# A change to a kernel

A Trainium2 kernel in Tile for eight cores. Each change is traced through the code before it is run; then its result is given, and at the end why.

## The reference

~~~python
import numpy as np
import jax
import jax.numpy as jnp
def _softmax(x, axis=-1):
    return jax.nn.softmax(x, axis=axis)
def _gelu(x):
    return jax.nn.gelu(x, approximate=True)
def _silu(x):
    return jax.nn.silu(x)
def _sigmoid(x):
    return jax.nn.sigmoid(x)
def _layernorm(x, axis=-1, eps=1e-05):
    m = jnp.mean(x, axis=axis, keepdims=True)
    v = jnp.var(x, axis=axis, keepdims=True)
    return (x - m) / jnp.sqrt(v + eps)
def _scatter_add(tgt, idx, src, axis=0):
    return tgt.at[idx].add(src)
def _segment_sum(src, seg, n):
    return jax.ops.segment_sum(src, seg, n)
kernel_name = 'mk_seq_postln_d1_jaxref_r2_3c4de4'
def setup_float32(seed: int=0):
    np.random.seed(seed)
    _w = jnp.asarray
    def _L0_attn_setup():
        import jax, jax.numpy as jnp
        import numpy as np
        B, S, D_IN, D_H = (8, 1024, 512, 512)
        LR = 0.01
        key = jax.random.key(0)
        ks = jax.random.split(key, 6)
        return {'in_seq': jax.random.normal(ks[0], (B, S, D_IN), jnp.float32), 'theta_K': jax.random.normal(ks[1], (D_H, D_IN), jnp.float32) * 0.02, 'theta_V': jax.random.normal(ks[2], (D_H, D_IN), jnp.float32) * 0.02, 'theta_Q': jax.random.normal(ks[3], (D_H, D_IN), jnp.float32) * 0.02, 'W0': jax.random.normal(ks[4], (D_H, D_H), jnp.float32) * 0.02, 'b0': jnp.zeros((D_H,), jnp.float32)}
    _L0_attn_in = _L0_attn_setup()
    def _L0_ffn_setup():
        import jax, jax.numpy as jnp
        import numpy as np
        E = 8
        K = 2
        key = jax.random.key(0)
        ks = jax.random.split(key, 8)
        B, T, d = (4, 1024, 512)
        h = 4 * d // E
        s = 0.02
        X = jax.random.normal(ks[0], (B, T, d), jnp.float32)
        routing_W = jax.random.normal(ks[1], (E, d), jnp.float32) * s
        expert_bias = jnp.zeros((E,), jnp.float32)
        sW1 = jax.random.normal(ks[2], (d, h), jnp.float32) * s
        sb1 = jnp.zeros((h,), jnp.float32)
        sW2 = jax.random.normal(ks[3], (h, d), jnp.float32) * s
        sb2 = jnp.zeros((d,), jnp.float32)
        rW1 = jax.random.normal(ks[4], (E, d, h), jnp.float32) * s
        rb1 = jnp.zeros((E, h), jnp.float32)
        rW2 = jax.random.normal(ks[5], (E, h, d), jnp.float32) * s
        rb2 = jnp.zeros((E, d), jnp.float32)
        return dict(X=X, routing_W=routing_W, expert_bias=expert_bias, sW1=sW1, sb1=sb1, sW2=sW2, sb2=sb2, rW1=rW1, rb1=rb1, rW2=rW2, rb2=rb2)
    _L0_ffn_in = _L0_ffn_setup()
    _d = {'L0_attn_in_seq': _L0_attn_in['in_seq'], 'L0_attn_theta_K': _L0_attn_in['theta_K'], 'L0_attn_theta_V': _L0_attn_in['theta_V'], 'L0_attn_theta_Q': _L0_attn_in['theta_Q'], 'L0_attn_W0': _L0_attn_in['W0'], 'L0_attn_b0': _L0_attn_in['b0'], 'L0_ffn_routing_W': _L0_ffn_in['routing_W'], 'L0_ffn_expert_bias': _L0_ffn_in['expert_bias'], 'L0_ffn_sW1': _L0_ffn_in['sW1'], 'L0_ffn_sb1': _L0_ffn_in['sb1'], 'L0_ffn_sW2': _L0_ffn_in['sW2'], 'L0_ffn_sb2': _L0_ffn_in['sb2'], 'L0_ffn_rW1': _L0_ffn_in['rW1'], 'L0_ffn_rb1': _L0_ffn_in['rb1'], 'L0_ffn_rW2': _L0_ffn_in['rW2'], 'L0_ffn_rb2': _L0_ffn_in['rb2']}
    _x0 = _d['L0_attn_in_seq']
    _d['L0_attn_in_seq'] = jax.random.normal(jax.random.fold_in(jax.random.key(0), 1), (2, 4096, 512), dtype=_x0.dtype)
    del _x0
    return _d
def reference_float32(L0_attn_in_seq, L0_attn_theta_K, L0_attn_theta_V, L0_attn_theta_Q, L0_attn_W0, L0_attn_b0, L0_ffn_routing_W, L0_ffn_expert_bias, L0_ffn_sW1, L0_ffn_sb1, L0_ffn_sW2, L0_ffn_sb2, L0_ffn_rW1, L0_ffn_rb1, L0_ffn_rW2, L0_ffn_rb2):
    def _L0_attn_ref(in_seq, theta_K, theta_V, theta_Q, W0, b0):
        import jax, jax.numpy as jnp
        import numpy as np
        B, S, D_IN, D_H = (8, 1024, 512, 512)
        LR = 0.01
        d_h = W0.shape[0]
        K = jnp.einsum('bsd,ed->bse', in_seq, theta_K)
        V = jnp.einsum('bsd,ed->bse', in_seq, theta_V)
        Q = jnp.einsum('bsd,ed->bse', in_seq, theta_Q)
        def step(carry, kvq):
            W, b = carry
            k, v, q = kvq
            pred = W @ k + b
            g = 2.0 / d_h * (pred - v)
            W = W - LR * jnp.outer(g, k)
            b = b - LR * g
            out = W @ q + b
            return ((W, b), out)
        def run_seq(k_s, v_s, q_s):
            _, ys = jax.lax.scan(step, (W0, b0), (k_s, v_s, q_s))
            return ys
        return jax.vmap(run_seq)(K, V, Q)
    def _L0_ffn_ref(X, routing_W, expert_bias, sW1, sb1, sW2, sb2, rW1, rb1, rW2, rb2):
        import jax, jax.numpy as jnp
        import numpy as np
        E = 8
        K = 2
        B, T, d = X.shape
        shared = jax.nn.silu(X @ sW1 + sb1) @ sW2 + sb2
        logits = jnp.einsum('btd,ed->bte', X, routing_W) + expert_bias
        activation = jnp.sqrt(jax.nn.softplus(logits))
        top_vals, top_idx = jax.lax.top_k(activation, K)
        combine = jnp.sum(jax.nn.one_hot(top_idx, E, dtype=X.dtype) * top_vals[..., None], axis=-2)
        Xf = X.reshape(-1, d)
        cf = combine.reshape(-1, E)
        hdn = jax.nn.silu(jnp.einsum('nd,edh->enh', Xf, rW1) + rb1[:, None, :])
        y = jnp.einsum('enh,ehd->end', hdn, rW2) + rb2[:, None, :]
        routed = jnp.einsum('ne,end->nd', cf, y).reshape(B, T, d)
        return shared + routed
    x = L0_attn_in_seq
    x = _layernorm(x + _L0_attn_ref(x, L0_attn_theta_K, L0_attn_theta_V, L0_attn_theta_Q, L0_attn_W0, L0_attn_b0), axis=-1)
    x = _layernorm(x + _L0_ffn_ref(x, L0_ffn_routing_W, L0_ffn_expert_bias, L0_ffn_sW1, L0_ffn_sb1, L0_ffn_sW2, L0_ffn_sb2, L0_ffn_rW1, L0_ffn_rb1, L0_ffn_rW2, L0_ffn_rb2), axis=-1)
    return x
_drawn_inputs = setup_float32
def setup_float32(seed=0):
    import zlib
    import numpy as np
    out = dict(_drawn_inputs(seed))
    spreads = {'L0_attn_b0': (0.0, 0.1),
     'L0_ffn_expert_bias': (0.0, 0.1),
     'L0_ffn_sb1': (0.0, 0.506),
     'L0_ffn_sb2': (0.0, 0.1),
     'L0_ffn_rb1': (0.0, 0.324),
     'L0_ffn_rb2': (0.0, 0.1)}
    factors = {'L0_attn_theta_K': 3.154, 'L0_attn_theta_V': 3.217}
    for name, (base, spread) in spreads.items():
        noise = np.random.default_rng([zlib.crc32(name.encode()), seed]).standard_normal(out[name].shape)
        drawn = base * np.exp(spread * noise) if base else spread * noise
        out[name] = jnp.asarray(drawn.astype(out[name].dtype))
    for name, factor in factors.items():
        out[name] = (out[name] * factor).astype(out[name].dtype)
    return out
def setup_inputs():
    return {k: jnp.asarray(v).astype(jnp.bfloat16) for k, v in setup_float32(0).items()}
def reference(**inputs):
    out = reference_float32(**{k: v.astype(jnp.float32) for k, v in inputs.items()})
    return jax.tree.map(lambda v: v.astype(jnp.bfloat16), out)
~~~

## The kernel

This version passes the check below. Lines that stand in the diff are not repeated here, as marked.

~~~python
import concourse.bass as bass
import concourse.tile as tile
from concourse import mybir
from concourse.libnrt import PhysicalAddress, get_dma_mask_from_physical, logical_to_physical_core_id
BF = mybir.dt.bfloat16
F32 = mybir.dt.float32
U32 = mybir.dt.uint32
ALU = mybir.AluOpType
ACT = mybir.ActivationFunctionType
P = 128
NB = 8
T = NB * P
D = 512
KC = 4
H = 256
E = 8
BETA = 0.01 * 2.0 / D
EPS = 1e-5
GROUPS = [list(range(8))]
SF = KC * 513 + 8
AF = 2 * KC * P + P
def input_shard_spec():
    seg = ("core_b", "hbm")
    return {
        "L0_attn_in_seq": ("core_a", seg, None),
        "L0_attn_theta_V": (seg, None),
        "L0_attn_W0": (seg, None),
        "L0_attn_b0": (seg,),
    }
NARM = 512
def _target(arm, rank):
    lg = arm.logical - arm.logical % 8 + rank
    ph = logical_to_physical_core_id(lg, arm.node_id_4, trn_type="TRN2")
    return ph, PhysicalAddress.from_phys(ph, node_id=arm.node_id_4)
def _engines(arm, ph):
    return [e for e in range(16) if get_dma_mask_from_physical(arm.pa.phys, ph) >> e & 1]
def _mask(engines):
    return sum(1 << e for e in engines)
def kernel(tc, ins, outs):
    nc = tc.nc
# ... lines 41 to 53 stand in the diff
                nc.scalar.activation(dst, src, ACT.Copy, scale=scale, bias=bias or 0.0)
        else:
            if scale is None:
                nc.vector.tensor_copy(dst, src)
            elif bias is None:
# ... lines 59 to 71 stand in the diff
        W1 = const.tile([P, 9, KC, H], BF, name="W1")
        W2 = const.tile([P, 9, 2, D], BF, name="W2")
        b1 = const.tile([P, 18], F32, name="b1")
        b2 = const.tile([16, D], BF, name="b2")
        rWT = const.tile([P, KC, E], BF, name="rWT")
        eb = const.tile([1, E], BF, name="eb")
        ident = const.tile([P, P], BF, name="ident")
        ones = const.tile([P, P], BF, name="ones")
        sAll = const.tile([P, 4, SF], BF, name="sAll")
        rcv = const.tile([P, 4, AF], BF, name="rcv")
        cc = es.enter_context(tc.collective(
            replica_groups=GROUPS, sems=2 + NPIECE,
            shared_outs=[sAll[:], rcv[:]] + [r[:, :, :, :] for r in res_out]))
        def to_group(dst_of, src_of, sem):
            for arm in tc.SwitchCoreId([mybir.EngineType.Pool], n=NARM):
                rank = arm.logical % 8
                for c in range(4):
                    ph, pa = _target(arm, rank - rank % 4 + c)
                    cc.remote_dma(dst_of(rank % 4), src_of(c), remote_sem=sem, pid=pa.pnc, routing_id=pa.rid,
                                  dma_engine_mask=_mask(_engines(arm, ph)))
        wk = es.enter_context(tc.tile_pool(name="wk", bufs=2))
        at = tc.tile_pool(name="attn", bufs=1)
        ap_ = at.__enter__()
        thK = ap_.tile([P, KC, D], BF, name="thK")
        thQ = ap_.tile([P, KC, D], BF, name="thQ")
        thV = ap_.tile([P, D], BF, name="thV")
        W0 = ap_.tile([P, D], BF, name="W0")
        b0 = ap_.tile([1, P], BF, name="b0")
        nhalf = const.tile([P, 1], F32, name="nhalf")
        nc.gpsimd.memset(nhalf[:], -0.5)
        xv = x_in[0].rearrange("(n p) d -> p n d", p=P)
        def ld_x(eng, i):
            eng.dma_start(out=xh[:, i, 0:D], in_=xv[:, i, :])
        ld_x(nc.sync, 0)
        nc.scalar.dma_start(out=thK[:], in_=ins["L0_attn_theta_K"][:, :].rearrange("(c p) d -> p c d", p=P))
        for i in range(1, NB):
            ld_x(nc.sync, i)
        nc.scalar.dma_start(out=W0[:], in_=ins["L0_attn_W0"][:, :])
        nc.scalar.dma_start(out=thV[:], in_=ins["L0_attn_theta_V"][:, :])
        nc.scalar.dma_start(out=b0[:], in_=ins["L0_attn_b0"][None, :])
        nc.sync.dma_start(out=thQ[:], in_=ins["L0_attn_theta_Q"][:, :].rearrange("(c p) d -> p c d", p=P))
        nc.sync.dma_start(out=W1[:, 0:8], in_=ins["L0_ffn_rW1"][:, :, :].rearrange("e (c p) h -> p e c h", p=P))
        nc.sync.dma_start(out=W1[:, 8], in_=ins["L0_ffn_sW1"][:, :].rearrange("(c p) h -> p c h", p=P))
        nc.sync.dma_start(out=W2[:, 0:8], in_=ins["L0_ffn_rW2"][:, :, :].rearrange("e (c p) d -> p e c d", p=P))
        nc.sync.dma_start(out=W2[:, 8], in_=ins["L0_ffn_sW2"][:, :].rearrange("(c p) d -> p c d", p=P))
        nc.sync.dma_start(out=b2[0:8, :], in_=ins["L0_ffn_rb2"][:, :])
        nc.sync.dma_start(out=b2[8:9, :], in_=ins["L0_ffn_sb2"][None, :])
        nc.sync.dma_start(out=eb[:], in_=ins["L0_ffn_expert_bias"][None, :])
        nc.gpsimd.memset(ones[:], 1.0)
# ... lines 121 to 131 stand in the diff
        def transpose_to(dst, srcs):
# ... lines 133 to 147 stand in the diff
            for m in range(KC):
                a = pst()
                for k in range(KC):
# ... lines 151 to 206 stand in the diff
            TT2 = inv.tile([P, NB, P], BF, name="TT2", tag="TT")
            for h in range(2):
                js = range(4 * h, 4 * h + 4)
# ... lines 210 to 247 stand in the diff
            for (c0, c1) in halves:
# ... lines 249 to 255 stand in the diff
                mm(a[:, c:c + 1], lhsT=Kh[:, i, c * P:(c + 1) * P], rhs=Zx[:, i, D:D + 1], start=(i == 0), stop=(i == NB - 1))
        for i in range(NB):
            mm(a[:, 4:5], lhsT=ones[:], rhs=Zx[:, i, D:D + 1], start=(i == 0), stop=(i == NB - 1))
# ... lines 259 to 329 stand in the diff
            nc.vector.bn_stats(stt[:], y)
            nc.vector.bn_aggr(mv[:, 0:2], stt[:])
            nc.vector.tensor_scalar(mv[:, 1:2], mv[:, 1:2], EPS, None, op0=ALU.add)
            nc.gpsimd.tensor_tensor(mv[:, 2:3], mv[:, 1:2], nhalf[:, 0:1], op=ALU.pow)
# ... lines 334 to 341 stand in the diff
            tb = slice(i * P, (i + 1) * P)
# ... lines 343 to 352 stand in the diff
        for i in range(NB):
            attn_out(i)
            if i >= 2:
                attn_T(i - 2)
        b1r = wk.tile([18, P], BF, name="b1r", bufs=1)
        nc.sync.dma_start(out=b1r[0:16, :], in_=ins["L0_ffn_rb1"][:, :].rearrange("e (c p) -> (e c) p", p=P))
        nc.sync.dma_start(out=b1r[16:18, :], in_=ins["L0_ffn_sb1"][:].rearrange("(c p) -> c p", p=P))
        rWr = wk.tile([E, D], BF, name="rWr", bufs=1)
        nc.sync.dma_start(out=rWr[:], in_=ins["L0_ffn_routing_W"][:, :])
        t = pst((P, 18), BF)
        nc.tensor.transpose(t[:], b1r[:], ident[0:18, 0:18])
        nc.vector.tensor_copy(b1[:], t[:])
        t = pst((P, KC, E), BF)
        for k in range(KC):
            nc.tensor.transpose(t[:, k, :], rWr[:, k * P:(k + 1) * P], ident[0:E, 0:E])
        nc.vector.tensor_copy(rWT[:], t[:])
        inv_p.__exit__(None, None, None)
        at.__exit__(None, None, None)
        fp = es.enter_context(tc.tile_pool(name="ffn", bufs=1))
        gate = fp.tile([P, NB, E], F32, name="gate")
        mask = fp.tile([P, NB, E], F32, name="mask")
        cmb = fp.tile([P, NB, 16], BF, name="cmb")
        cT = fp.tile([16, T], BF, name="cT")
        cbc = fp.tile([P, E, T], BF, name="cbc")
        res = fp.tile([P, NB, D], BF, name="res")
        iota8 = fp.tile([P, E], F32, name="iota8")
        nc.gpsimd.iota(iota8[:], pattern=[[1, E]], base=0, channel_multiplier=0, allow_small_or_imprecise_dtypes=True)
        nc.gpsimd.memset(cmb[:], 0.0)
        nc.gpsimd.memset(cmb[:, :, 8:9], 1.0)
        hs = [fp.tile([P, 18, 512], BF, name="hs%d" % n) for n in range(2)]
        def gate_h(n, e, m):
            q = 2 * e + m
            nc.vector.tensor_tensor(hs[n][:, q, :], hs[n][:, q, :], cbc[:, e, n * 512:(n + 1) * 512], op=ALU.mult)
        def ffn1(n, e, gated=True):
            for m in range(2):
                a = pst()
                for k in range(KC):
                    mm(a[:], lhsT=W1[:, e, k, m * P:(m + 1) * P], rhs=x2T[:, k, n * 512:(n + 1) * 512],
                       start=(k == 0), stop=(k == KC - 1))
                q = 2 * e + m
                nc.scalar.activation(hs[n][:, q, :], a[:], ACT.Silu, bias=b1[:, q:q + 1])
                if e < 8 and gated:
                    gate_h(n, e, m)
        def routing(blocks):
            i0, i1 = blocks[0], blocks[-1] + 1
            a = pst((P, len(blocks), E))
            for i in blocks:
                tb = slice(i * P, (i + 1) * P)
                for k in range(KC):
                    mm(a[:, i - i0, :], lhsT=x2T[:, k, tb], rhs=rWT[:, k, :], start=(k == 0), stop=False)
                mm(a[:, i - i0, :], lhsT=ones[0:1, :], rhs=eb[:], start=False, stop=True)
            nc.vector.tensor_copy(L[:, i0:i1, :], a[:])
            for i in blocks:
                m8 = wk.tile([P, 8], F32, name="m8", tag="m8")
                i8 = wk.tile([P, 8], U32, name="i8", tag="i8")
                f8 = wk.tile([P, 8], F32, name="f8", tag="f8")
                nc.vector.max(m8[:], L[:, i, :])
                nc.vector.max_index(i8[:], m8[:], L[:, i, :])
                nc.vector.tensor_copy(f8[:], i8[:])
                nc.vector.tensor_scalar(mask[:, i, :], iota8[:], f8[:, 0:1], None, op0=ALU.is_equal)
                nc.vector.scalar_tensor_tensor(out=mask[:, i, :], in0=iota8[:], scalar=f8[:, 1:2], in1=mask[:, i, :],
                                               op0=ALU.is_equal, op1=ALU.add)
        def combine_T():
            for h in range(2):
                t = pst((16, 4, P), BF)
                for q in range(4):
                    nc.tensor.transpose(t[:, q, :], cmb[:, 4 * h + q, :], ident[:])
                nc.vector.tensor_copy(cT[:, h * 512:(h + 1) * 512], t[:].rearrange("p a b -> p (a b)"))
            cdr = nc.dram_tensor("cdr", [E, T], BF)
            for h in range(2):
                nc.sync.dma_start(out=cdr[:, h * 512:(h + 1) * 512], in_=cT[0:E, h * 512:(h + 1) * 512])
                nc.sync.dma_start(out=cbc[:, :, h * 512:(h + 1) * 512],
                                  in_=cdr[:, h * 512:(h + 1) * 512].partition_broadcast(P))
        ov = out[:, :, :].rearrange("b s d -> (b s) d").rearrange("(r n p) d -> r n p d", r=8, p=P)
# ... lines 427 to 433 stand in the diff
                    cc.wait_inc(sem, 3 * 16 + 4 * 8, acquire=[res_out[q][:, :, :, :]])
                    nc.sync.dma_start(out=ov[1:8, q * BP:(q + 1) * BP], in_=res_out[q][:, :, :, :])
                else:
                    ph, pa = _target(arm, 0)
                    cc.remote_dma(res_out[q][rank - 1].rearrange("n p d -> p n d"), src, remote_sem=sem,
                                  pid=pa.pnc, routing_id=pa.rid, dma_engine_mask=_mask(_engines(arm, ph)))
        def ffn2(i):
            n = i // 4
            a = pst()
            o = (i - 4 * n) * P
            for q in [16, 17] + list(range(16)):
                mm(a[:], lhsT=hs[n][:, q, o:o + P], rhs=W2[:, q // 2, q % 2, :], start=(q == 16), stop=False)
            mm(a[:], lhsT=cT[0:9, i * P:(i + 1) * P], rhs=b2[0:9, :], start=False, stop=True)
            y = wk.tile([P, D], F32, name="y", tag="y", bufs=3)
            nc.vector.tensor_tensor(y[:], a[:], x2[:, i, :], op=ALU.add)
            layernorm(res[:, i, :], y[:])
        routing([0, 1, 2, 3])
        attn_T(6)
        ffn1(0, 8)
        attn_T(7)
        routing([4, 5, 6, 7])
        nc.scalar.activation(gate[:], L[:], ACT.Softplus)
        nc.scalar.activation(gate[:], gate[:], ACT.Sqrt)
        nc.vector.tensor_tensor(cmb[:, :, 0:8], gate[:], mask[:], op=ALU.mult)
        ffn1(0, 0, False)
        ffn1(0, 1, False)
        combine_T()
        for e in range(2):
            for m in range(2):
                gate_h(0, e, m)
        for e in range(2, 8):
            ffn1(0, e)
        ffn1(1, 8)
        for i in range(4):
            ffn2(i)
            if i % BP == BP - 1:
                send(i // BP)
        for e in range(8):
            ffn1(1, e)
        for i in range(4, 8):
            ffn2(i)
            if i % BP == BP - 1:
                send(i // BP)
        man.close()
~~~

## The check

Each version is built for the chip and then run in the instruction-level simulator with its race detector on. The run must end, and the outputs must be finite and agree with the reference within bounds. A version can fail by a data race, a semaphore race, a deadlock, NaN or inf, wrong values, a read of memory that it has not written, or a refusal by the build. The simulator fills memory that was never written with NaN and refuses most reads of bytes that still belong to an earlier tile. Tile gives a tile its slot at its first write; tiles of one tag take their slots in the order in which the code first writes them, while other ready work may be reordered; a deadlock over slots is found when the kernel is built.

## Change 1, to the kernel above

~~~diff
--- before.py
+++ after.py
@@ -41,13 +41,17 @@
     out = outs[0]
     mm = nc.tensor.matmul
     x_in = ins["L0_attn_in_seq"]
-    NPIECE = 4
+    NPIECE = 8
     BP = NB // NPIECE
     res_out = [nc.dram_tensor("res_all%d" % q, [7, BP, P, D], BF) for q in range(NPIECE)]
-    flip = [0]
-    def evac(dst, src, scale=None, bias=None):
-        flip[0] ^= 1
-        if flip[0]:
+    import contextlib
+    from collections import deque
+    load = {"A": 0.0, "D": 0.0}
+    def evac(dst, src, scale=None, bias=None, eng=None, us=0.5):
+        if eng is None:
+            eng = "A" if load["A"] <= load["D"] else "D"
+        load[eng] += us * (1.0 if eng == "A" else 1.3)
+        if eng == "A":
             if scale is None:
                 nc.scalar.copy(dst, src)
             else:
@@ -59,13 +63,43 @@
                 nc.vector.tensor_scalar(dst, src, scale, None, op0=ALU.mult)
             else:
                 nc.vector.tensor_scalar(dst, src, scale, bias, op0=ALU.mult, op1=ALU.add)
-    import contextlib
+    class Filler:
+        def __init__(self):
+            self.q = deque()
+        def add(self, name, gen):
+            self.q.append((name, gen))
+        def run(self, us):
+            while self.q and us > 0:
+                try:
+                    us -= next(self.q[0][1])
+                except StopIteration:
+                    self.q.popleft()
+        def need(self, name):
+            while any(n == name for n, _ in self.q):
+                self.run(0.01)
+        def settle(self):
+            if self.q:
+                for _ in self.q[0][1]:
+                    pass
+                self.q.popleft()
+        def drain(self):
+            while self.q:
+                self.run(1.0)
+    fill = Filler()
     es = contextlib.ExitStack()
     with es:
         const = es.enter_context(tc.tile_pool(name="const", bufs=1))
-        ps = es.enter_context(tc.tile_pool(name="ps", bufs=8, space=bass.MemoryType.PSUM))
+        ps = es.enter_context(tc.tile_pool(name="ps", bufs=5, space=bass.MemoryType.PSUM))
+        fil_p = tc.tile_pool(name="psf", bufs=3, space=bass.MemoryType.PSUM)
+        psf = [fil_p.__enter__()]
+        man = es.enter_context(contextlib.ExitStack())
+        man.enter_context(tc.manual_schedule(engines={mybir.EngineType.PE}))
         def pst(shape=(P, 512), dt=F32):
             return ps.tile(list(shape), dt, name="acc", tag="acc")
+        def psfill(shape=(P, 512), dt=F32):
+            if psf[0] is None:
+                return pst(shape, dt)
+            return psf[0].tile(list(shape), dt, name="fil", tag="fil")
         xh = const.tile([P, NB, D + 1], BF, name="xh")
         x2 = const.tile([P, NB, D], BF, name="x2")
         x2T = const.tile([P, KC, T], BF, name="x2T")
@@ -121,11 +155,11 @@
         nc.gpsimd.memset(xh[:, :, D:D + 1], 1.0)
         nc.gpsimd.affine_select(out=ident[:], in_=ones[:], pattern=[[-1, P]], compare_op=ALU.is_equal,
                                 fill=0.0, base=0, channel_multiplier=1)
-        maskS = ap_.tile([P, P], F32, name="maskS")
+        maskS = ap_.tile([P, 4, P], F32, name="maskS")
         maskP = ap_.tile([P, P], F32, name="maskP")
         nc.gpsimd.memset(maskS[:], -BETA)
         nc.gpsimd.memset(maskP[:], BETA)
-        nc.gpsimd.affine_select(out=maskS[:], in_=maskS[:], pattern=[[1, P]], compare_op=ALU.is_gt,
+        nc.gpsimd.affine_select(out=maskS[:], in_=maskS[:], pattern=[[0, 4], [1, P]], compare_op=ALU.is_gt,
                                 fill=0.0, base=0, channel_multiplier=-1)
         nc.gpsimd.affine_select(out=maskP[:], in_=maskP[:], pattern=[[1, P]], compare_op=ALU.is_ge,
                                 fill=0.0, base=0, channel_multiplier=-1)
@@ -133,15 +167,23 @@
             t = pst((P, len(srcs), P), BF)
             for k, s in enumerate(srcs):
                 nc.tensor.transpose(t[:, k, :], s, ident[:])
-            evac(dst, t[:])
-        xT = ap_.tile([P, KC, T], BF, name="xT")
+            evac(dst, t[:], us=0.35)
+        def transpose_fill(dst, srcs):
+            t = psfill((P, len(srcs), P), BF)
+            for k, s in enumerate(srcs):
+                nc.tensor.transpose(t[:, k, :], s, ident[:])
+                if k < len(srcs) - 1:
+                    yield 0.07
+            evac(dst, t[:], us=0.35)
+            yield 0.07
+        xT = ap_.tile([P, KC, T], BF, name="xT", tag="xT")
         thKT = ap_.tile([P, KC, D], BF, name="thKT", tag="thT")
         for i in range(NB):
             transpose_to(xT[:, :, i * P:(i + 1) * P], [xh[:, i, k * P:(k + 1) * P] for k in range(KC)])
             if i == 1:
                 for c in range(KC):
                     transpose_to(thKT[:, :, c * P:(c + 1) * P], [thK[:, c, k * P:(k + 1) * P] for k in range(KC)])
-        KT = ap_.tile([P, KC, T], BF, name="KT")
+        KT = ap_.tile([P, KC, T], BF, name="KT", tag="KT")
         Kh = ap_.tile([P, NB, D + 1], BF, name="Kh", tag="Kh")
         nc.gpsimd.memset(Kh[:, :, D:D + 1], 1.0)
         for n in range(2):
@@ -151,56 +193,110 @@
                     mm(a[:], lhsT=thKT[:, k, m * P:(m + 1) * P], rhs=xT[:, k, n * 512:(n + 1) * 512],
                        start=(k == 0), stop=(k == KC - 1))
                 evac(KT[:, m, n * 512:(n + 1) * 512], a[:])
+        ident4 = ap_.tile([P, 4, P], BF, name="ident4")
+        nident = ap_.tile([P, P], BF, name="nident")
+        for q in range(4):
+            nc.gpsimd.tensor_copy(ident4[:, q, :], ident[:])
+        nc.gpsimd.tensor_scalar(nident[:], ident[:], -1.0, None, op0=ALU.mult)
+        AT = ap_.tile([P, 36 * P], BF, name="AT", tag="AT")
+        PT = ap_.tile([P, 36 * P], BF, name="PT")
+        QT = ap_.tile([P, KC, T], BF, name="QT")
+        thQT = ap_.tile([P, KC, D], BF, name="thQT", tag="thT")
+        Zx = ap_.tile([P, NB, D + 1], BF, name="Zx")
+        wcol = ap_.tile([P, NB], F32, name="wcol")
         w0T = ap_.tile([P, KC, P], BF, name="w0T")
-        thVT = ap_.tile([P, KC, P], BF, name="thVT")
-        transpose_to(w0T[:], [W0[:, k * P:(k + 1) * P] for k in range(KC)])
-        transpose_to(thVT[:], [thV[:, k * P:(k + 1) * P] for k in range(KC)])
-        Est = ap_.tile([P, KC, P], F32, name="Est")
-        Wst = ap_.tile([P, KC, P], F32, name="Wst")
-        bst = ap_.tile([P, P], F32, name="bst")
-        a = pst((P, KC, P))
-        for c in range(KC):
-            for k in range(KC):
-                mm(a[:, c, :], lhsT=thK[:, k, c * P:(c + 1) * P], rhs=w0T[:, k, :], start=(k == 0), stop=(k == KC - 1))
-        nc.vector.tensor_tensor(Est[:], thVT[:], a[:], op=ALU.subtract)
-        nc.vector.tensor_copy(Wst[:], w0T[:])
-        a = pst((P, P))
-        mm(a[:], lhsT=ones[0:1, :], rhs=b0[:], start=True, stop=True)
-        nc.vector.tensor_copy(bst[:], a[:])
-        AT = ap_.tile([P, 36 * P], BF, name="AT", tag="AT")
         def tri(t, j, t0, w):
             o = (NB * j - j * (j - 1) // 2) * P + t0 - j * P
             return t[:, o:o + w]
-        def tri_scores(dst, lT, rT, scale, mask):
-            for j in range(NB):
-                t0 = j * P
-                a = pst((P, P))
-                for k in range(KC):
-                    mm(a[:], lhsT=lT[:, k, t0:t0 + P], rhs=rT[:, k, t0:t0 + P], start=(k == 0), stop=(k == KC - 1))
-                nc.vector.scalar_tensor_tensor(out=tri(dst, j, t0, P), in0=a[:], scalar=1.0, in1=mask[:],
-                                               op0=ALU.add, op1=ALU.mult)
+        def f_off(dst, lT, rT, scale, j, t0, w):
+            a = psfill((P, w))
+            for k in range(KC):
+                mm(a[:], lhsT=lT[:, k, j * P:(j + 1) * P], rhs=rT[:, k, t0:t0 + w], start=(k == 0), stop=(k == KC - 1))
+                if k < KC - 1:
+                    yield 0.25 * w / 512
+            evac(tri(dst, j, t0, w), a[:], scale, scale, us=0.45 * w / 512 + 0.05)
+            yield 0.25 * w / 512
+        def offs(name, dst, lT, rT, scale):
             for j in range(NB):
                 t0 = (j + 1) * P
                 while t0 < T:
                     w = min(512, T - t0)
-                    a = pst((P, w))
-                    for k in range(KC):
-                        mm(a[:], lhsT=lT[:, k, j * P:(j + 1) * P], rhs=rT[:, k, t0:t0 + w],
-                           start=(k == 0), stop=(k == KC - 1))
-                    evac(tri(dst, j, t0, w), a[:], scale, scale)
+                    fill.add("%s%d" % (name, j), f_off(dst, lT, rT, scale, j, t0, w))
                     t0 += w
-        tri_scores(AT, KT, KT, -BETA, maskS)
+        def f_qt(n, m):
+            a = psfill()
+            for k in range(KC):
+                mm(a[:], lhsT=thQT[:, k, m * P:(m + 1) * P], rhs=xT[:, k, n * 512:(n + 1) * 512],
+                   start=(k == 0), stop=(k == KC - 1))
+                if k < KC - 1:
+                    yield 0.25
+            evac(QT[:, m, n * 512:(n + 1) * 512], a[:])
+            yield 0.25
+        def f_qdiag(j):
+            t0 = j * P
+            a = psfill((P, P))
+            for k in range(KC):
+                mm(a[:], lhsT=KT[:, k, t0:t0 + P], rhs=QT[:, k, t0:t0 + P], start=(k == 0), stop=(k == KC - 1))
+                if k < KC - 1:
+                    yield 0.07
+            nc.vector.scalar_tensor_tensor(out=tri(PT, j, t0, P), in0=a[:], scalar=1.0, in1=maskP[:],
+                                           op0=ALU.add, op1=ALU.mult)
+            load["D"] += 0.25
+            yield 0.07
+        def f_pz(n, m):
+            smax = 4 * (n + 1)
+            a = psfill()
+            for s in range(smax):
+                o = max(0, s * P - n * 512)
+                mm(a[:, o:512], lhsT=Zx[:, s, m * P:(m + 1) * P], rhs=tri(PT, s, n * 512 + o, 512 - o),
+                   start=(s == 0), stop=(s == smax - 1))
+                if s < smax - 1:
+                    yield 0.25 * (512 - o) / 512
+            evac(PZT[:, m, n * 512:(n + 1) * 512], a[:])
+            yield 0.1
+        def f_w():
+            a = psfill((P, NB))
+            for i in range(NB):
+                for s in range(i + 1):
+                    mm(a[:, i:i + 1], lhsT=tri(PT, s, i * P, P), rhs=Zx[:, s, D:D + 1], start=(s == 0), stop=(s == i))
+                    if s < i:
+                        yield 0.06
+                if i < NB - 1:
+                    yield 0.06
+            nc.vector.tensor_scalar(wcol[:], a[:], -1.0, 1.0, op0=ALU.mult, op1=ALU.add)
+            yield 0.06
+        offs("kk", AT, KT, KT, -BETA)
+        for i in range(NB):
+            fill.add("kn", transpose_fill(Kh[:, i, 0:D].rearrange("p (c q) -> p c q", c=KC),
+                                          [KT[:, k, i * P:(i + 1) * P] for k in range(KC)]))
+        fill.add("w0", transpose_fill(w0T[:], [W0[:, k * P:(k + 1) * P] for k in range(KC)]))
+        for c in range(KC):
+            fill.add("thq", transpose_fill(thQT[:, :, c * P:(c + 1) * P], [thQ[:, c, k * P:(k + 1) * P] for k in range(KC)]))
+        for n in range(2):
+            for m in range(KC):
+                fill.add("qt", f_qt(n, m))
+        for j in range(NB):
+            fill.add("qd", f_qdiag(j))
+        offs("qk", PT, KT, QT, BETA)
         inv_p = tc.tile_pool(name="inv", bufs=2)
         inv = inv_p.__enter__()
-        TT = None
         NT = inv.tile([P, NB, P], BF, name="NT", tag="NT")
         Nn = inv.tile([P, NB, P], BF, name="Nn", tag="Nn")
         TT = inv.tile([P, NB, P], BF, name="TT", tag="TT")
-        for j in range(NB):
-            nc.gpsimd.tensor_copy(NT[:, j, :], tri(AT, j, j * P, P))
-            nc.vector.tensor_tensor(TT[:, j, :], tri(AT, j, j * P, P), ident[:], op=ALU.add)
         for h in range(2):
-            transpose_to(Nn[:, 4 * h:4 * h + 4, :], [tri(AT, j, j * P, P) for j in range(4 * h, 4 * h + 4)])
+            a = pst((P, 4, P))
+            for q in range(4):
+                t0 = (4 * h + q) * P
+                for k in range(KC):
+                    mm(a[:, q, :], lhsT=KT[:, k, t0:t0 + P], rhs=KT[:, k, t0:t0 + P], start=(k == 0), stop=(k == KC - 1))
+            hs4 = slice(4 * h, 4 * h + 4)
+            nc.vector.scalar_tensor_tensor(out=NT[:, hs4, :], in0=a[:], scalar=1.0, in1=maskS[:], op0=ALU.add, op1=ALU.mult)
+        fill.run(0.6)
+        for h in range(2):
+            hs4 = slice(4 * h, 4 * h + 4)
+            transpose_to(Nn[:, hs4, :], [NT[:, j, :] for j in range(4 * h, 4 * h + 4)])
+            nc.vector.tensor_tensor(TT[:, hs4, :], NT[:, hs4, :], ident4[:], op=ALU.add)
+            fill.run(0.3)
         for lev in range(6):
             NT2 = inv.tile([P, NB, P], BF, name="NT2", tag="NT")
             Nn2 = inv.tile([P, NB, P], BF, name="Nn2", tag="Nn")
@@ -210,38 +306,67 @@
                 a = pst((P, 4, P))
                 for q, j in enumerate(js):
                     mm(a[:, q, :], lhsT=NT[:, j, :], rhs=Nn[:, j, :], start=True, stop=True)
-                evac(Nn2[:, 4 * h:4 * h + 4, :], a[:])
+                evac(Nn2[:, 4 * h:4 * h + 4, :], a[:], eng="A")
                 if lev < 5:
                     a = pst((P, 4, P))
                     for q, j in enumerate(js):
                         mm(a[:, q, :], lhsT=Nn[:, j, :], rhs=NT[:, j, :], start=True, stop=True)
                     evac(NT2[:, 4 * h:4 * h + 4, :], a[:])
+                fill.run(0.25)
             for h in range(2):
                 js = range(4 * h, 4 * h + 4)
                 a = pst((P, 4, P))
                 for q, j in enumerate(js):
                     mm(a[:, q, :], lhsT=Nn2[:, j, :], rhs=TT[:, j, :], start=True, stop=True)
                 nc.vector.tensor_tensor(TT2[:, 4 * h:4 * h + 4, :], a[:], TT[:, 4 * h:4 * h + 4, :], op=ALU.add)
+                load["D"] += 0.6
+                fill.run(0.25)
             NT, Nn, TT = NT2, Nn2, TT2
-        Zx = ap_.tile([P, NB, D + 1], BF, name="Zx")
         halves = [(0, 256), (256, 513)]
+        accs = {}
+        def z_pre(i):
+            for h, (c0, c1) in enumerate(halves):
+                a = accs[i, h] = pst((P, c1 - c0))
+                for j in range(i - 1):
+                    mm(a[:], lhsT=tri(AT, j, i * P, P), rhs=Zx[:, j, c0:c1], start=(j == 0), stop=False)
+                    yield 0.13
         for i in range(NB):
-            for (c0, c1) in halves:
+            if i > 0:
+                fill.need("kk%d" % (i - 1))
+            pre = z_pre(i + 1) if i + 1 < NB else iter(())
+            rs = []
+            for h, (c0, c1) in enumerate(halves):
                 if i == 0:
-                    rhs = xh[:, 0, c0:c1]
-                else:
-                    a = pst((P, c1 - c0))
-                    for j in range(i):
-                        mm(a[:], lhsT=tri(AT, j, i * P, P), rhs=Zx[:, j, c0:c1], start=(j == 0), stop=(j == i - 1))
-                    r = inv.tile([P, 257], BF, name="r", tag="r", bufs=4)
-                    nc.vector.tensor_tensor(r[:, 0:c1 - c0], a[:], xh[:, i, c0:c1], op=ALU.add)
-                    rhs = r[:, 0:c1 - c0]
+                    rs.append(xh[:, 0, c0:c1])
+                    continue
+                if i == 1:
+                    accs[i, h] = pst((P, c1 - c0))
+                a = accs[i, h]
+                mm(a[:], lhsT=tri(AT, i - 1, i * P, P), rhs=Zx[:, i - 1, c0:c1], start=(i == 1), stop=True)
+                r = inv.tile([P, 257], BF, name="r", tag="r", bufs=4)
+                nc.vector.tensor_tensor(r[:, 0:c1 - c0], a[:], xh[:, i, c0:c1], op=ALU.add)
+                rs.append(r[:, 0:c1 - c0])
+            def gap(us):
+                for _ in range(8):
+                    if us <= 0:
+                        return
+                    c = next(pre, None)
+                    if c is None:
+                        break
+                    us -= c
+                fill.run(us)
+            if i > 0:
+                gap(0.45)
+            for h, (c0, c1) in enumerate(halves):
                 a2 = pst((P, c1 - c0))
-                mm(a2[:], lhsT=TT[:, i, :], rhs=rhs, start=True, stop=True)
+                mm(a2[:], lhsT=TT[:, i, :], rhs=rs[h], start=True, stop=True)
                 nc.scalar.copy(Zx[:, i, c0:c1], a2[:])
-        for i in range(NB):
-            transpose_to(Kh[:, i, 0:D].rearrange("p (c q) -> p c q", c=KC),
-                         [KT[:, k, i * P:(i + 1) * P] for k in range(KC)])
+                load["A"] += 0.3
+                load["D"] += 0.35
+            gap(0.35)
+            for _ in pre:
+                pass
+        fill.need("kn")
         sS = ap_.tile([P, SF], BF, name="sS")
         nc.gpsimd.memset(sS[:, KC * 513:], 0.0)
         for c in range(KC):
@@ -249,7 +374,7 @@
                 a = pst((P, c1 - c0))
                 for i in range(NB):
                     mm(a[:], lhsT=Zx[:, i, c * P:(c + 1) * P], rhs=Kh[:, i, c0:c1], start=(i == 0), stop=(i == NB - 1))
-                evac(sS[:, c * 513 + c0:c * 513 + c1], a[:], BETA)
+                evac(sS[:, c * 513 + c0:c * 513 + c1], a[:], BETA, us=0.3)
         a = pst((P, 8))
         for c in range(KC):
             for i in range(NB):
@@ -259,71 +384,87 @@
         nc.vector.tensor_scalar(sS[:, KC * 513:KC * 513 + 5], a[:, 0:5], BETA, None, op0=ALU.mult)
         to_group(lambda r: sAll[:, r, :], lambda c: sS[:], cc.sems[0])
         cc.wait_inc(cc.sems[0], 64, acquire=[sAll[:]], expected_ns=7000)
+        PZT = ap_.tile([P, KC, T], BF, name="PZT", tag="AT")
+        for n in range(2):
+            for m in range(KC):
+                fill.add("pz", f_pz(n, m))
+        fill.add("w", f_w())
+        fill.run(3.0)
+        fill.need("w0")
+        fill.settle()
+        psf[0] = None
+        fil_p.__exit__(None, None, None)
+        st_p = tc.tile_pool(name="pstate", bufs=1, space=bass.MemoryType.PSUM)
+        pss = st_p.__enter__()
+        Ep = pss.tile([P, KC, P], F32, name="Ep")
+        Wp = pss.tile([P, KC, P], F32, name="Wp")
+        bp = pss.tile([P, P], F32, name="bp")
+        nw0T = inv.tile([P, KC, P], BF, name="nw0T", bufs=1)
+        nc.gpsimd.tensor_scalar(nw0T[:], w0T[:], -1.0, None, op0=ALU.mult)
+        for c in range(KC):
+            mm(Ep[:, c, :], lhsT=thV[:, c * P:(c + 1) * P], rhs=ident[:], start=True, stop=False)
+            for k in range(KC):
+                mm(Ep[:, c, :], lhsT=thK[:, k, c * P:(c + 1) * P], rhs=nw0T[:, k, :], start=False, stop=(k == KC - 1))
+        for c in range(KC):
+            mm(Wp[:, c, :], lhsT=W0[:, c * P:(c + 1) * P], rhs=ident[:], start=True, stop=True)
+        mm(bp[:], lhsT=ones[0:1, :], rhs=b0[:], start=True, stop=True)
         sMy = sAll
         snd = ap_.tile([P, 4, AF], BF, name="snd", tag="Kh")
+        s1f = inv.tile([P, 3, 8], F32, name="s1f", bufs=1)
+        Dg = inv.tile([P, 3, 5, P], BF, name="Dg", bufs=1)
         for j in range(4):
             Wb = snd[:, j, 0:512].rearrange("p (c q) -> p c q", c=KC)
             Eb = snd[:, j, 512:1024].rearrange("p (c q) -> p c q", c=KC)
-            nc.vector.tensor_copy(Eb, Est[:])
-            nc.scalar.copy(Wb, Wst[:])
-            nc.vector.tensor_copy(snd[:, j, 1024:1152], bst[:])
+            bb = snd[:, j, 1024:1152]
+            nc.scalar.copy(Eb[:, 0:2, :], Ep[:, 0:2, :])
+            nc.vector.tensor_copy(Eb[:, 2:4, :], Ep[:, 2:4, :])
+            nc.vector.tensor_copy(bb, bp[:])
+            nc.scalar.copy(Wb, Wp[:])
+            if j == 0:
+                fill.run(4.5)
             if j < 3:
-                a = pst((P, KC, P))
+                nc.vector.tensor_scalar(s1f[:, j, 0:5], sMy[:, j, KC * 513:KC * 513 + 5], -1.0, None, op0=ALU.mult)
+                for c in range(5):
+                    nc.gpsimd.tensor_scalar(Dg[:, j, c, :], ident[:], s1f[:, j, c:c + 1], None, op0=ALU.mult)
+                fill.run(0.4)
+                Bn = inv.tile([P, KC, P], BF, name="Bn", tag="Bn")
+                for h in range(2):
+                    a = pst((P, 2, P))
+                    for q in range(2):
+                        c = 2 * h + q
+                        for k in range(KC):
+                            mm(a[:, q, :], lhsT=sMy[:, j, k * 513 + c * P:k * 513 + (c + 1) * P], rhs=Eb[:, k, :],
+                               start=(k == 0), stop=False)
+                        mm(a[:, q, :], lhsT=Dg[:, j, c, :], rhs=bb, start=False, stop=True)
+                    if h == 0:
+                        nc.scalar.activation(Bn[:, 0:2, :], a[:], ACT.Copy, scale=-1.0)
+                    else:
+                        nc.vector.tensor_scalar(Bn[:, 2:4, :], a[:], -1.0, None, op0=ALU.mult)
+                for k in range(KC):
+                    mm(bp[:], lhsT=sMy[:, j, k * 513 + 512:k * 513 + 513].to_broadcast([P, P]), rhs=Eb[:, k, :],
+                       start=False, stop=False, skip_group_check=True)
+                mm(bp[:], lhsT=Dg[:, j, 4, :], rhs=bb, start=False, stop=True, skip_group_check=True)
+                fill.run(0.3)
                 for c in range(KC):
                     for k in range(KC):
-                        mm(a[:, c, :], lhsT=sMy[:, j, k * 513 + c * P:k * 513 + (c + 1) * P], rhs=Eb[:, k, :],
-                           start=(k == 0), stop=(k == KC - 1))
-                ab = pst((P, P))
-                for k in range(KC):
-                    mm(ab[:], lhsT=sMy[:, j, k * 513 + 512:k * 513 + 513].to_broadcast([P, P]), rhs=Eb[:, k, :],
-                       start=(k == 0), stop=(k == KC - 1))
-                s1f = inv.tile([P, 8], F32, name="s1f", tag="s1f")
-                nc.vector.tensor_scalar(s1f[:, 0:5], sMy[:, j, KC * 513:KC * 513 + 5], -1.0, None, op0=ALU.mult)
-                Bm = inv.tile([P, KC, P], F32, name="Bm", tag="Bm")
-                Bb = inv.tile([P, KC, P], BF, name="Bb", tag="Bb")
-                for c in range(KC):
-                    nc.vector.scalar_tensor_tensor(out=Bm[:, c, :], in0=bst[:], scalar=s1f[:, c:c + 1], in1=a[:, c, :],
-                                                   op0=ALU.mult, op1=ALU.add)
-                nc.scalar.copy(Bb[:], Bm[:])
-                a = pst((P, KC, P))
-                for c in range(KC):
-                    for k in range(KC):
-                        mm(a[:, c, :], lhsT=thK[:, k, c * P:(c + 1) * P], rhs=Bb[:, k, :], start=(k == 0), stop=(k == KC - 1))
-                nc.vector.tensor_tensor(Est[:], Est[:], a[:], op=ALU.subtract)
-                nc.gpsimd.tensor_tensor(Wst[:], Wst[:], Bm[:], op=ALU.add)
-                nc.vector.scalar_tensor_tensor(out=ab[:], in0=bst[:], scalar=s1f[:, 4:5], in1=ab[:], op0=ALU.mult, op1=ALU.add)
-                nc.vector.tensor_tensor(bst[:], bst[:], ab[:], op=ALU.add)
+                        mm(Ep[:, c, :], lhsT=thK[:, k, c * P:(c + 1) * P], rhs=Bn[:, k, :], start=False, stop=(k == KC - 1),
+                           skip_group_check=True)
+                mm(Wp[:], lhsT=nident[:], rhs=Bn[:], start=False, stop=True, skip_group_check=True)
         to_group(lambda r: rcv[:, r, :], lambda c: snd[:, c, :], cc.sems[1])
         cc.wait_inc(cc.sems[1], 64, acquire=[rcv[:]], expected_ns=4500)
         st = rcv
-        thQT = ap_.tile([P, KC, D], BF, name="thQT", tag="thT")
-        for c in range(KC):
-            transpose_to(thQT[:, :, c * P:(c + 1) * P], [thQ[:, c, k * P:(k + 1) * P] for k in range(KC)])
-        QT = ap_.tile([P, KC, T], BF, name="QT")
-        for n in range(2):
-            for m in range(KC):
-                a = pst()
-                for k in range(KC):
-                    mm(a[:], lhsT=thQT[:, k, m * P:(m + 1) * P], rhs=xT[:, k, n * 512:(n + 1) * 512],
-                       start=(k == 0), stop=(k == KC - 1))
-                evac(QT[:, m, n * 512:(n + 1) * 512], a[:])
-        PT = ap_.tile([P, 36 * P], BF, name="PT")
-        tri_scores(PT, KT, QT, BETA, maskP)
-        PZT = ap_.tile([P, KC, T], BF, name="PZT", tag="AT")
-        wrow = ap_.tile([1, T], BF, name="wrow")
-        for n in range(2):
-            smax = 4 * (n + 1)
-            for m in range(KC + 1):
-                lo, hi = (m * P, (m + 1) * P) if m < KC else (D, D + 1)
-                a = pst((hi - lo, 512))
-                for s in range(smax):
-                    o = max(0, s * P - n * 512)
-                    mm(a[:, o:512], lhsT=Zx[:, s, lo:hi], rhs=tri(PT, s, n * 512 + o, 512 - o),
-                       start=(s == 0), stop=(s == smax - 1))
-                if m < KC:
-                    evac(PZT[:, m, n * 512:(n + 1) * 512], a[:])
-                else:
-                    nc.scalar.activation(wrow[:, n * 512:(n + 1) * 512], a[:], ACT.Copy, scale=-1.0, bias=1.0)
+        st_p.__exit__(None, None, None)
+        fill.drain()
+        xbs = [ap_.tile([P, 4, D], F32, name="xb%d" % h, tag=("xT", "KT")[h]) for h in range(2)]
+        for i in range(NB):
+            xbv = xbs[i // 4][:, i % 4, :].rearrange("p (c q) -> p c q", c=KC)
+            if i < 3:
+                nc.vector.scalar_tensor_tensor(out=xbv, in0=st[:, :, 1024:1152], scalar=wcol[:, i:i + 1],
+                                               in1=xh[:, i, 0:D].rearrange("p (c q) -> p c q", c=KC),
+                                               op0=ALU.mult, op1=ALU.add)
+            else:
+                nc.scalar.activation(xbv, st[:, :, 1024:1152], ACT.Copy, scale=wcol[:, i:i + 1])
+                nc.gpsimd.tensor_tensor(xbs[i // 4][:, i % 4, :], xbs[i // 4][:, i % 4, :], xh[:, i, 0:D], op=ALU.add)
         def layernorm(dst, y):
             stt = wk.tile([P, 6], F32, name="stt", tag="stt", bufs=4)
             mv = wk.tile([P, 4], F32, name="mv", tag="mv", bufs=4)
@@ -334,8 +475,6 @@
             nc.vector.scalar_tensor_tensor(out=mv[:, 3:4], in0=mv[:, 0:1], scalar=-1.0, in1=mv[:, 2:3],
                                            op0=ALU.mult, op1=ALU.mult)
             nc.scalar.activation(dst, y, ACT.Identity, bias=mv[:, 3:4], scale=mv[:, 2:3])
-        man = es.enter_context(contextlib.ExitStack())
-        man.enter_context(tc.manual_schedule(engines={mybir.EngineType.PE}))
         L = wk.tile([P, NB, E], F32, name="L", bufs=1)
         def attn_out(i):
             a = pst()
@@ -343,10 +482,9 @@
             for k in range(KC):
                 mm(a[:], lhsT=QT[:, k, tb], rhs=st[:, :, k * P:(k + 1) * P], start=(k == 0), stop=False)
             for k in range(KC):
-                mm(a[:], lhsT=PZT[:, k, tb], rhs=st[:, :, 512 + k * P:512 + (k + 1) * P], start=False, stop=False)
-            mm(a[:], lhsT=wrow[:, tb], rhs=st[0:1, :, 1024:1152], start=False, stop=True)
+                mm(a[:], lhsT=PZT[:, k, tb], rhs=st[:, :, 512 + k * P:512 + (k + 1) * P], start=False, stop=(k == KC - 1))
             y = wk.tile([P, D], F32, name="y", tag="y", bufs=3)
-            nc.vector.tensor_tensor(y[:], a[:], xh[:, i, 0:D], op=ALU.add)
+            nc.vector.tensor_tensor(y[:], a[:], xbs[i // 4][:, i % 4, :], op=ALU.add)
             layernorm(x2[:, i, :], y[:])
         def attn_T(i):
             transpose_to(x2T[:, :, i * P:(i + 1) * P], [x2[:, i, k * P:(k + 1) * P] for k in range(KC)])
@@ -427,7 +565,7 @@
         def send(q):
             sem = cc.sems[2 + q]
             src = res[:, q * BP:(q + 1) * BP, :]
-            nc.sync.dma_start(out=ov[0, q * BP:(q + 1) * BP].rearrange("n p d -> p n d"), in_=src)
+            nc.scalar.dma_start(out=ov[0, q * BP:(q + 1) * BP].rearrange("n p d -> p n d"), in_=src)
             for arm in tc.SwitchCoreId([mybir.EngineType.Pool, mybir.EngineType.SP], n=NARM):
                 rank = arm.logical % 8
                 if rank == 0:
~~~

### Trace

1. Hunks in order.
- `NPIECE` goes 4→8, so `BP` = 1, `res_out` becomes eight [7,1,P,D] tensors and there are 10 semaphores. `evac` picks its engine by load.
- `Filler` is added. Pool `ps` goes 8→5 banks and `psf` takes 3. `manual_schedule` for PE moves to the front.
- `maskS` becomes [P,4,P]. `transpose_fill` is added, and `xT` and `KT` get tags.
- Scores, QT, PT, PZT, `wcol` and the `Kh` transposes become generators. `ident4` and `nident` are new. `NT` is built straight from PSUM.
- The Zx loop gets `z_pre` with `accs`.
- `psf` closes and `pstate` opens with `Ep`, `Wp`, `bp`, which replace `Est`, `Wst`, `bst`. `Bn`, `Dg` and `nw0T` are new.
- `xbs` reuses tags xT and KT. The bias term moves from a matmul to `xbs`. The `send` store moves to the scalar queue.

2. Bank count: 5 + 3 = 8 while fillers run. After `fill.settle()` the front generator is exhausted, so no half-open tile remains in `psf`. `fil_p.__exit__` then frees three banks, and `Ep` (4·128·4 = 2048 bytes), `Wp` (2048) and `bp` (512, padded to a bank) take them. Later fillers go through `pst`. The count closes at 8.

3. Can the five `acc` slots deadlock in the Zx loop?
- At i=0, `z_pre(1)` has `range(0)`: two tiles are named but never written, so they take no slot. At i=1 the line `if i == 1: accs[i, h] = pst(...)` replaces them.
- At i=4 the live tiles are accs[4,0] and accs[4,1], released by the add into `r`. `pre` opens accs[5,0] and then accs[5,1], each written immediately after its `pst`. Two `a2` follow, each drained by `nc.scalar.copy`.
- The peak is four accumulators plus one `a2`, and none of the drains waits on a later matmul. At i=7 `pre` is empty.

4. Does `z_pre` read Zx or AT early? `z_pre(i+1)` uses j in 0..i-1. Zx[:, i-1] was copied in the previous trip, and `fill.need("kk%d" % (i - 1))` has queued every AT row up to i-1. The final term `tri(AT, i - 1, ...)` is covered by the same line, with `start=(i == 1)` and `stop=True`. At i=7, kk6 exists, with one 128-wide piece. Diagonal AT blocks are no longer written, and no printed reader touches them: Zx uses j<i, and the inversion uses `NT`.

5. Filler order and reused tags.
- The queue runs kk, kn, w0, thq, qt, qd, qk, pz, w: each producer precedes its reader.
- `PZT` reuses "AT" after the last `AT` read. `snd` reuses "Kh" after the sS matmuls, with `need("kn")` before them.
- `xbs` is 4·512·4 = 8192 bytes, equal to `xT`'s 4·1024·2, and follows `fill.drain()`, which ends the last reads of `xT` and `KT`.

6. Algebra of the new state update.
- `Bn` is −B, so `thK·Bn` subtracts as the old `Est` line did. `nident` times `Bn` adds B to W.
- `Dg` is diag(s1f), so `Dg·bb` equals the old per-partition product. `bp` collects S·E plus `Dg[4]·bb`.
- `wcol` is 1 minus the old sum, and `xbs` adds it times `st[:, :, 1024:1152]`, whose rows are all equal.
- The intended formulas agree with the removed ones.

7. The new in-place accumulation relies on PSUM's written bits. Do they survive the initialisation? The lines are `mm(Ep[:, c, :], ..., rhs=ident[:], start=True, stop=False)` for c = 0..3, then four `start=False` terms each.
- All four column blocks of `Ep` share one 2 KiB bank on all four quadrants. The Trainium skill's PSUM page states that the first-matmul flag clears the bits, not the data, of the whole bank on the quadrants written.
- c=0: bits set on columns 0-127, group finished. c=1: its `start=True` clears columns 0-127, then sets 128-255. c=3: only columns 384-511 stay set.
- The data of all four blocks is right at this moment, so the j=0 copy into `snd` is right.

8. First update, j=0: `mm(Ep[:, 0, :], ..., start=False, skip_group_check=True)`.
- For c=0, k=0, the bits of columns 0-127 are clear, so the product overwrites the initial E and sets the bits. k=1..3 add. c=1 and c=2 go the same way. Only c=3 adds onto its old value.
- Nothing in between sets the bits: `nc.scalar.copy` and `tensor_copy` only read, and the skill says only TensorE changes them. `skip_group_check` silences a check and restores no bit.

9. `Wp` follows the same pattern: four `start=True` matmuls leave bits on columns 384-511 only. `mm(Wp[:], lhsT=nident[:], rhs=Bn[:], start=False, ...)` then overwrites 0-383 with B, losing W0 for three of four blocks. `bp` has a single `start=True` in its own bank, so its bits stay set and it accumulates properly.

10. Reach: `snd[:, 1]` to `snd[:, 3]` carry E and W without their initial terms in three blocks. `to_group` sends them to ranks 1-3 of each group of four. W0 has spread 0.02 over 512 terms against q near 0.45, so W0·q is about 0.2 beside x of order 1. Losing three quarters of its variance moves the pre-norm sum by about 0.17, and routing picks shift too. The numbers stay finite: everything overwritten is ordinary product data.

11. Remaining places.
- `Ep[:, 0:2]` is read by ScalarE and `Ep[:, 2:4]` by VectorE in one bank; Tile serialises same-bank pairs of two engines.
- GpSimd's new operands are all in SBUF.
- `f_w` opens eight groups in one bank, but each finishes before the next starts and none is reopened, so clearing bits there is harmless.
- With `BP` = 1 each `send(q)` uses its own semaphore 2+q, up to index 9 of 10.

12. Weighing: slots, tags and filler order close. The certain fault on every schedule, since PE order is manual, is the bank-wide bit clear in steps 7-9. It raises no error and leaves finite numbers. The forecast is wrong values on the cores that receive states after the first update.

Verdict before the run: it gives wrong values (chance of passing: 13 in 100).

### Result

The version gave wrong values.

~~~text
AssertionError: relative error 1.606720e-01 > 2e-2
assert 0.16067201884652094 < 0.02
~~~

## Trying a fix

Steps 7 to 9 found this: the repeated `start=True` leaves written bits only in the last column block of `Ep` and `Wp`, so later updates lose initial terms. That explains 1.606720e-01 against the 2e-2 bound. Each bank needs one bank-wide starting matmul.

~~~diff
--- before.py
+++ after.py
@@ -402,10 +402,12 @@
         nw0T = inv.tile([P, KC, P], BF, name="nw0T", bufs=1)
         nc.gpsimd.tensor_scalar(nw0T[:], w0T[:], -1.0, None, op0=ALU.mult)
+        thVT = inv.tile([P, KC, P], BF, name="thVT", tag="Bn")
+        transpose_to(thVT[:], [thV[:, k * P:(k + 1) * P] for k in range(KC)])
+        mm(Ep[:], lhsT=ident[:], rhs=thVT[:], start=True, stop=True)
         for c in range(KC):
-            mm(Ep[:, c, :], lhsT=thV[:, c * P:(c + 1) * P], rhs=ident[:], start=True, stop=False)
             for k in range(KC):
-                mm(Ep[:, c, :], lhsT=thK[:, k, c * P:(c + 1) * P], rhs=nw0T[:, k, :], start=False, stop=(k == KC - 1))
-        for c in range(KC):
-            mm(Wp[:, c, :], lhsT=W0[:, c * P:(c + 1) * P], rhs=ident[:], start=True, stop=True)
+                mm(Ep[:, c, :], lhsT=thK[:, k, c * P:(c + 1) * P], rhs=nw0T[:, k, :], start=False, stop=(k == KC - 1),
+                   skip_group_check=True)
+        mm(Wp[:], lhsT=ident[:], rhs=w0T[:], start=True, stop=True)
         mm(bp[:], lhsT=ones[0:1, :], rhs=b0[:], start=True, stop=True)
         sMy = sAll
~~~

One matmul writes all 512 columns of each state bank and sets every bit, so all later terms add. The identity products give the same transposed `thV` and `W0`. `thVT` shares the two `Bn` slots, so it adds no space, and its readers precede the second `Bn`. The initial `Ep` terms use the same call form as the updates, which already ran. A second numerical fault behind the first remains possible, but the printed algebra closes. Chance of passing: 88 in 100.

The patched version passed the check.

The pass confirms that bank-wide starts for `Ep` and `Wp` cure the fault; it was not run on a chip. The patch gives up the direct products of `thV` into `Ep` and of `W0` into `Wp`: `thVT` costs four transposes and a copy out, while `w0T` was there already. "Each bank needs one bank-wide starting matmul" is false: a start on the first block written alone would do, and `bp` already had its single start.

## Why change 1 failed

The rule that decides is the zero region on the Trainium skill's PSUM page: a first matmul clears the written bits of its whole bank on the quadrants written, and leaves the data. That is why the j=0 copies into `snd` were right and the loss appeared only from `snd[:, 1]` on. The earlier passing kernel kept `Est` and `Wst` in SBUF and updated them with `tensor_tensor`, which uses no bits. The page measured this rule on trn2, so a chip would be harmed too, with no error raised.

The trace in hindsight. The forecast was right, by the real cause: step 7 decided it, and steps 8 and 9 carried it through the first update.

Step 3 is false in "The peak is four accumulators plus one `a2`": `a2` for h=0 needs `rs[0]`, whose add has already freed that trip's first accumulator, so at most four tiles are live, within five slots. Its order at i=4 is false too: `gap(0.45)` takes only the four steps of `pre` that fill accs[5,0], so accs[5,1] opens after the two `a2`.

Step 10's size was an estimate, and the measured error is of that order. The patched version keeps the slot counts, the filler order and the state algebra, and adds `thVT` under the tag Bn, so in the simulator these do not fail.

To carry over. When state is kept in PSUM and is updated later with `start=False`, list every `start=True` in that bank and quadrant after each block's first write: a later start clears the earlier blocks' bits, so their next update overwrites. Treat `skip_group_check=True` as a sign that this must be worked out by hand.
